# A change to a kernel

A Trainium2 kernel in raw Bass. Each change is traced through the code before it is run; then its result is given, and at the end why.

## The inputs

The reference program's inputs, by name, type and shape:

~~~text
L0_attn_a_x: float32 [4, 1024, 128]
L0_attn_a_W_DQ: float32 [128, 32]
L0_attn_a_W_UQ: float32 [32, 128]
L0_attn_a_W_QR: float32 [32, 64]
L0_attn_a_W_DKV: float32 [128, 32]
L0_attn_a_W_UK: float32 [32, 128]
L0_attn_a_W_UV: float32 [32, 128]
L0_attn_a_W_KR: float32 [128, 4]
L0_attn_a_W_O: float32 [128, 128]
L0_attn_b_Wc_down: float32 [128, 64]
L0_attn_b_Wq_up: float32 [64, 128]
L0_attn_b_Wkv_up: float32 [64, 16]
L0_attn_b_Wc_proj: float32 [128, 128]
L0_ffn_w_gate: int32 [384, 128]
L0_ffn_w_up: int32 [384, 128]
L0_ffn_w_down: int32 [128, 384]
L1_attn_a_Wl: float32 [32, 128]
L1_attn_a_bl: float32 [32]
L1_attn_a_Wb: float32 [32, 128]
L1_attn_a_Wc: float32 [128, 32]
L1_attn_a_Dp: float32 [128]
L1_attn_b_Wq: float32 [128, 128]
L1_attn_b_bq: float32 [128]
L1_attn_b_Wk: float32 [128, 128]
L1_attn_b_bk: float32 [128]
L1_attn_b_Wv: float32 [128, 128]
L1_attn_b_bv: float32 [128]
L1_attn_b_Wa: float32 [1, 128]
L1_attn_b_ba: float32 [1]
L1_attn_b_Wb: float32 [1, 128]
L1_attn_b_bb: float32 [1]
L1_attn_b_Wg: float32 [128, 128]
L1_attn_b_bg: float32 [128]
L1_attn_b_Wo: float32 [128, 128]
L1_attn_b_bo: float32 [128]
L1_ffn_scale: float32 [128]
L1_ffn_gate_w: float32 [16, 128]
L1_ffn_gate_b: float32 [16]
L1_ffn_mlp1_w: float32 [16, 256, 128]
L1_ffn_mlp1_b: float32 [16, 256]
L1_ffn_mlp2_w: float32 [16, 128, 128]
L1_ffn_mlp2_b: float32 [16, 128]
~~~

## The kernel

This version passes the check below. Parts that the changes do not touch are left out, as marked.

~~~python
from contextlib import ExitStack
import numpy as np
import concourse.bass as bass
from concourse import mybir
F32 = mybir.dt.float32
BF16 = mybir.dt.bfloat16
I32 = mybir.dt.int32
ALU = mybir.AluOpType
ACT = mybir.ActivationFunctionType
AX_X = mybir.AxisListType.X
P = 128
B, S, D = 4, 1024, 128
TOK = B * S
NT = TOK // P
TB = S // P
GW = 512
NG = TOK // GW
GT = GW // P
H, DH, DR = 16, 8, 4
HG = H // 4
LAT_A, LAT_B = 32, 64
HID = 384
HC = HID // P
NS = 32
E, TOPK = 16, 4
LN_EPS = 1e-5
NEG = -1.0e30
LOWEST = -3.0e38
# ... lines 29 to 33 left out
class Stage:
# ... lines 35 to 43 left out
    def sb(self, name, shape, dt=F32):
        return self.ctx.enter_context(self.nc.sbuf_tensor(f"{self.name}_{name}", shape, dt))
    def ps(self, name, shape, dt=F32):
        return self.ctx.enter_context(self.nc.psum_tensor(f"{self.name}_{name}", shape, dt))
    def sem(self, name):
        self.sems.append(self.nc.alloc_semaphore(f"{self.name}_{name}"))
        return self.sems[-1]
# ... lines 51 to 70 left out
def norm_stage(nc, name, X, XnT, C, gain=None):
    rms = gain is not None
    with Stage(nc, name) as st:
# ... lines 74 to 87 left out
        s_sum = st.sem("sum")
# ... lines 89 to 95 left out
        s_pow = st.sem("pow")
# ... lines 97 to 181 left out
def gated_mlp(nc, name, X, XnT, C, w_gate, w_up, w_down):
    scale = float(np.float32(1.0 / 127.0))
    with Stage(nc, name) as st:
# ... lines 185 to 203 left out
        weights = ((wgT, gate), (wuT, up), (wdT, down))
# ... lines 205 to 247 left out
        def _(dve):
# ... lines 249 to 251 left out
            for k, (wT, bank) in enumerate(weights):
                dve.wait_ge(s_turn, k + 1)
                src = bank[:, 0, 0:HC, :] if k == 2 else bank[:, 0, 0:HC * P].rearrange("p (c n) -> p c n", c=HC)
# ... lines 255 to 268 left out
SEGMENTS = [[(0, 0, 1024)], [(1, 0, 896), (7, 896, 128)], [(2, 0, 768), (6, 768, 256)],
            [(3, 0, 640), (5, 640, 384)], [(4, 0, 512)]]
NSEG = len(SEGMENTS)
ITS = B * HG
def width(k):
    return sum(w for _, _, w in SEGMENTS[k])
# ... lines 275 to 286 left out
def project_a(nc, name, XnT, C, W, scratch, V):
    with Stage(nc, name) as st:
# ... lines 289 to 296 left out
        NR = H * DR + DR
# ... lines 298 to 319 left out
        s_turned = st.sem("turned")
# ... lines 321 to 326 left out
        rows = (P, P, NR)
        block = st.block()
        @block.sync
        def _(sp):
# ... lines 331 to 336 left out
            with sp.Fori(0, NG // 2) as r:
                for u in range(2):
                    g = r * 2 + u
                    cols = slice(u * GW, (u + 1) * GW)
# ... lines 341 to 411 left out
        def _(act):
# ... lines 413 to 417 left out
            def step(r, u, final=False):
                g = r * 2 + u
                act.wait_ge(s_out[u], 16 * NOUT * (r + 1))
                for w, ready in ((0, s_q), (1, s_k), (2, s_turned)):
                    n = rows[w]
                    src = turned[:, :] if w == 2 else p_qk[:, w, :]
# ... lines 424 to 438 left out
        def _(dve):
# ... lines 440 to 442 left out
            with dve.Fori(0, NG // 2) as r:
                for u in range(2):
                    g = r * 2 + u
                    cols = slice(u * GW, (u + 1) * GW)
# ... lines 447 to 450 left out
                    for w in range(3):
                        n = rows[w]
                        src = turned[:, :] if w == 2 else p_qk[:, w, :]
                        dve.wait_ge(s_p1, g * 3 + w + 1)
                        dve.wait_ge(s_p3, g * 3 + w + 1)
                        dve.tensor_tensor(rest[0:n, w, :], src, parts[0:n, u, w, 0, :], ALU.subtract).then_inc(s_rest, 1)
# ... lines 457 to 459 left out
def attend(nc, name, rows, V, OT, C, scale, load, nload):
    with Stage(nc, name) as st:
        Q = st.sb("Q", [rows, 2, 4, S], BF16)
        K = st.sb("K", [rows, 2, 4, S], BF16)
        Pr = st.sb("Pr", [P, 3, 4, S])
        PR_SLOT = (0, 1, 2, 0, 1, 2, 0, 1, 2, 1)
        ago = [next(a for a in range(1, 2 * NSEG) if PR_SLOT[n - a] == PR_SLOT[n]) for n in range(2 * NSEG)]
        Vs = st.sb("Vs", [P, 2, TB, 4, 32])
        scores = st.ps("scores", [P, 3, S])
        summed = st.ps("summed", [P, S])
        SLOT = (0, 1, 2, 1)
        s_load = [st.sem("load0"), st.sem("load1")]
        s_set = st.sem("set")
        s_vs = st.sem("vs")
        s_scores = st.sem("scores")
        s_exp = st.sem("exp")
        s_clip = st.sem("clip")
        s_mask = st.sem("mask")
        s_sum = st.sem("sum")
        s_ot = st.sem("ot")
        SC0 = 2 * 4 * NSEG
        EX0 = 4
        SU0 = 2 * NSEG
        OT0 = 1
        LAST = ITS // 2 - 1
        block = st.block()
        @block.sync
        def _(sp):
            with sp.Fori(0, ITS // 2) as r:
                for u in range(2):
                    it = r * 2 + u
                    sp.wait_ge(s_scores, it * (4 * NSEG) + SC0 - 4 * NSEG)
                    load(sp, Q, K, it, u, s_load[u])
        @block.gpsimd
        def _(pool):
            pool.memset(Vs[:, :, :, :, :], 0.0).then_inc(s_set, 1)
            pool.wait_ge(s_set, 1)
            pool.memset(Vs[:, :, :, :, DH:DH + 1], 1.0).then_inc(s_set, 1)
            pool.wait_ge(s_set, 2)
            def values(it, u):
                pool.wait_ge(s_sum, it * NSEG + SU0 - NSEG)
                src = V[:, bass.ds(it, 1), :, :].squeeze(1).rearrange("p k (j d) -> p k j d", j=4)
                pool.tensor_copy(Vs[:, u, :, :, 0:DH], src).then_inc(s_vs, 1)
            def iteration(r, u, final=False):
                it = r * 2 + u
                for k in range(NSEG):
                    firsts = [c0 for _, c0, _ in SEGMENTS[k]]
                    n = len(firsts)
                    for j in range(4):
                        pool.wait_ge(s_clip, (it * NSEG + k) * 4 + j + 1)
                        w = Pr[:, PR_SLOT[NSEG * u + k], j, :]
                        if n == 2:
                            w = w.rearrange("p (a n) -> p a n", n=P)[:, 0:firsts[1] // P + 1:firsts[1] // P, :]
                        else:
                            w = w[:, 0:P].rearrange("p (a n) -> p a n", n=P)
                        pool.tensor_tensor(w, w, seen[n], ALU.mult).then_inc(s_mask, 1)
                    if k == 1 and not final:
                        values(it + 1, 1 - u)
# ... lines 518 to 525 left out
        def _(pe):
            def make_scores(it, u, k, j):
                n = it * (4 * NSEG) + (4 * k + j)
                pe.wait_ge(s_exp, n + (3 if j % 2 else 1))
                out = scores[:, SLOT[j], :]
                for kb, c0, w in SEGMENTS[k]:
                    keys = K[:, u, j, kb * P:(kb + 1) * P]
                    at = c0
                    while at < c0 + w:
                        end = min(c0 + w, (at // GW + 1) * GW)
                        q0 = kb * P + at - c0
                        mm = pe.matmul(out[:, at:end], keys, Q[:, u, j, q0:q0 + end - at], start=True, stop=True)
                        at = end
                mm.then_inc(s_scores, 1)
            def pieces(k):
                return [(kb, c0, a, b) for kb, c0, _ in SEGMENTS[k]
                        for a, b in ((kb * P, GW), (max(kb * P, GW), S)) if a < b]
            def sum_values(u, k, some):
                for kb, c0, q0, q1 in some:
                    for j in range(4):
                        mm = pe.matmul(summed[32 * j:32 * j + 32, q0:q1], Vs[:, u, kb, j, :],
                                       Pr[:, PR_SLOT[NSEG * u + k], j, c0 + q0 - kb * P:c0 + q1 - kb * P],
                                       start=(kb == 0), stop=(kb == (3 if q1 == GW else 4)),
                                       skip_group_check=True)
                return mm
            def loads(r, u):
                pe.wait_ge(s_load[u], nload * 16 * (r + 1))
            def group(it, u, k):
                return (it, u, k) if k < NSEG else (it + 1, 1 - u, k - NSEG)
            def iteration(r, u, final=False):
                it = r * 2 + u
                pe.wait_ge(s_vs, it + 1)
                for k in range(NSEG):
                    ahead = None if final and k + 2 >= NSEG else group(it, u, k + 2)
                    if ahead:
                        make_scores(*ahead, 1)
                        make_scores(*ahead, 2)
                    pe.wait_ge(s_mask, (it * NSEG + k) * 4 + 4)
                    if k == 0:
                        pe.wait_ge(s_ot, it + 1)
                    some = pieces(k)
                    cut = (len(some) + 1) // 2 if ago[(NSEG * u + k + 2) % (2 * NSEG)] > 2 else len(some)
                    mm = sum_values(u, k, some[:cut])
                    if cut == len(some):
                        mm.then_inc(s_sum, 1)
                    if ahead:
                        make_scores(*ahead, 3)
                    if k + 3 == NSEG and not final:
                        loads(r + u, 1 - u)
                    if not (final and k + 3 >= NSEG):
                        make_scores(*group(it, u, k + 3), 0)
                    if some[cut:]:
                        sum_values(u, k, some[cut:]).then_inc(s_sum, 1)
            pe.sem_inc(s_scores, SC0)
            pe.sem_inc(s_sum, SU0)
# ... lines 581 to 591 left out
        def _(act):
            act.sem_inc(s_exp, EX0)
            with act.Fori(0, ITS // 2) as r:
                for u in range(2):
                    it = r * 2 + u
                    for k in range(NSEG):
                        act.wait_ge(s_sum, it * NSEG + (k + 1 - ago[NSEG * u + k] + SU0))
                        for j in range(4):
                            n = it * (4 * NSEG) + (4 * k + j)
                            act.wait_ge(s_scores, n + 1 + SC0)
                            w = width(k)
                            act.activation(Pr[:, PR_SLOT[NSEG * u + k], j, 0:w], scores[:, SLOT[j], 0:w], ACT.Exp,
                                           scale=scale).then_inc(s_exp, 1)
        @block.vector
        def _(dve):
            lo, hi = float(np.exp(-CLIP * scale)), float(np.exp(CLIP * scale))
            def clip(it, u, k, heads):
                for j in heads:
                    dve.wait_ge(s_exp, it * (4 * NSEG) + (4 * k + j + 1 + EX0))
                    w = Pr[:, PR_SLOT[NSEG * u + k], j, 0:width(k)]
                    dve.tensor_scalar(w, w, lo, hi, ALU.max, ALU.min).then_inc(s_clip, 1)
            def read_sums(it):
                dve.wait_ge(s_sum, it * NSEG + (NSEG + SU0))
                dve.tensor_copy(OT[:, bass.ds(it, 1), :].squeeze(1), summed[:, :]).then_inc(s_ot, 1)
            def iteration(r, u):
                it = r * 2 + u
                for k in range(2, NSEG):
                    clip(it, u, k, range(4))
                clip(it + 1, 1 - u, 0, range(4))
                clip(it + 1, 1 - u, 1, (0, 1))
                read_sums(it)
                clip(it + 1, 1 - u, 1, (2, 3))
            dve.sem_inc(s_ot, OT0)
# ... lines 625 to 633 left out
def project_out(nc, name, X, OT, C, w_o, scratch):
    with Stage(nc, name) as st:
# ... lines 636 to 653 left out
        def _(sp):
            for j in range(4):
                row = 32 * j + DH
                sp.dma_start(scratch.sums[j:j + 1, :, :], OT[row:row + 1, :, :]).then_inc(s_even, 16)
# ... lines 658 to 660 left out
            src = w_o.rearrange("(g j d) n -> j d g n", g=HG, j=4)
            for j in range(4):
                sp.dma_start(wo[32 * j:32 * j + DH, :, :], src[j]).then_inc(s_w, 16)
# ... lines 664 to 666 left out
            for j in range(4):
                row = 32 * j + DH
                sp.dma_start(OT[row:row + 1, :, :], scratch.sums[j:j + 1, :, :]).then_inc(s_back, 16)
# ... lines 670 to 702 left out
        def _(dve):
# ... lines 704 to 707 left out
            def scale(r, u):
                g = r * 2 + u
                dve.wait_ge(s_y, g + 1)
                for hg in range(HG):
                    dve.wait_ge(s_fac, g * HG + (hg + 1))
                    o = OT[:, bass.ds(r * HG + hg, 1), u * GW:(u + 1) * GW].squeeze(1)
                    dve.tensor_tensor(heads[:, u, hg, :], factor[:, hg, :], o, ALU.mult).then_inc(s_heads, 1)
            def add(r, u):
                g = r * 2 + u
                dve.wait_ge(s_y, g + 3)
                xt = X[:, bass.ds(g * GT, GT), :]
# ... lines 719 to 728 left out
def attention_a(nc, name, X, XnT, C, W):
    scratch = Scratch(nc, name, True)
    with ExitStack() as ctx:
        V = ctx.enter_context(nc.sbuf_tensor(f"{name}_V", [P, ITS, TB, 4 * DH], F32))
        project_a(nc, f"{name}p", XnT, C, W, scratch, V)
        def load(sp, Q, K, it, u, sem):
            one = bass.ds(it, 1)
            for i in range(PARTS):
                qc = scratch.qc[one, i, :, :].squeeze(0).rearrange("(j d) t -> d j t", d=DH)
                qr = scratch.qr[one, i, :, :].squeeze(0).rearrange("(j d) t -> d j t", d=DR)
                kc = scratch.kc[one, :, :, :].squeeze(0).rearrange("i (j d) t -> i d j t", d=DH)
                kr = scratch.kr[one, :, :, :].squeeze(0)
                for m in range(PARTS):
                    a, b = (i * PARTS + m) * DH, QC + (i * PARTS + m) * DR
                    sp.dma_start(Q[a:a + DH, u, :, :], qc).then_inc(sem, 16)
                    sp.dma_start(Q[b:b + DR, u, :, :], qr).then_inc(sem, 16)
                    sp.dma_start(K[a:a + DH, u, :, :], kc[m]).then_inc(sem, 16)
                    sp.dma_start(K[b:b + DR, u, :, :],
                                 kr[m:m + 1].rearrange("i d t -> d i t").to_broadcast([DR, 4, S])).then_inc(sem, 16)
        OT = ctx.enter_context(nc.sbuf_tensor(f"{name}_OT", [P, ITS, S], F32))
        attend(nc, f"{name}s", QC + QR, V, OT, C, float((DH + DR) ** -0.5), load, 4 * PAIRS)
        project_out(nc, f"{name}o", X, OT, C, W['W_O'], scratch)
def project_b(nc, name, XnT, C, W, scratch, V):
    with Stage(nc, name) as st:
        wd = st.sb("wd", [P, LAT_B])
        wq = st.sb("wq", [LAT_B, P])
        wkv = st.sb("wkv", [LAT_B, 2 * DH])
# ... lines 756 to 758 left out
        p_lat = st.ps("p_lat", [LAT_B, GW])
        p_q = st.ps("p_q", [P, GW])
        p_k = st.ps("p_k", [DH, GW])
        p_v = st.ps("p_v", [P, GT, P])
# ... lines 763 to 775 left out
        rows = (P, DH)
# ... lines 777 to 779 left out
        def _(sp):
            for dst, src in ((wd, W['Wc_down']), (wq, W['Wq_up']), (wkv, W['Wkv_up'])):
                sp.dma_start(dst[:, :], src).then_inc(s_w, 16)
            sp.sem_inc(s_out[0], 16 * NOUT)
            sp.sem_inc(s_out[1], 16 * NOUT)
            with sp.Fori(0, NG // 2) as r:
                for u in range(2):
                    g = r * 2 + u
                    cols = slice(u * GW, (u + 1) * GW)
                    sp.wait_ge(s_p3, g * 2 + 4)
                    for hg in range(HG):
                        for w, dram, a, n in ((0, scratch.qc, 4 * DH * hg, 4 * DH), (1, scratch.kc, 0, DH)):
                            dst = dram[bass.ds(r * HG + hg, 1), :, :, cols].squeeze(0).rearrange("i e t -> e i t")
# ... lines 793 to 796 left out
        def _(pool):
            pool.sem_inc(s_p3, 2)
            with pool.Fori(0, NG // 2) as r:
                for u in range(2):
                    g = r * 2 + u
                    for w in range(2):
                        n = rows[w]
# ... lines 804 to 807 left out
        def _(pe):
            pe.wait_ge(s_w, 48)
            pe.sem_inc(s_v, 2)
            with pe.Fori(0, NG // 2) as r:
                for u in range(2):
                    g = r * 2 + u
                    pe.wait_ge(s_lats, g + 1)
                    pe.matmul(p_lat[:, :], wd[:, :], XnT[:, bass.ds(g * GW, GW)], start=True,
                              stop=True).then_inc(s_lat, 1)
                    pe.wait_ge(s_lats, g + 2)
                    pe.wait_ge(s_rest, g * 2 + 2)
                    pe.matmul(p_q[:, :], wq[:, :], lat[:, u, :], start=True, stop=True).then_inc(s_q, 1)
                    pe.matmul(p_k[:, :], wkv[:, 0:DH], lat[:, u, :], start=True, stop=True).then_inc(s_k, 1)
                    pe.wait_ge(s_vout, g + 1)
                    for i in range(GT):
                        mm = pe.matmul(p_v[:, i, 0:DH], lat[:, u, i * P:(i + 1) * P], wkv[:, DH:2 * DH],
                                       start=True, stop=True)
                    mm.then_inc(s_v, 1)
        @block.scalar
        def _(act):
            act.sem_inc(s_lats, 1)
            with act.Fori(0, NG // 2) as r:
                for u in range(2):
                    g = r * 2 + u
                    act.wait_ge(s_lat, g + 1)
                    act.wait_ge(s_v, g + 1)
                    act.copy(lat[:, u, :], p_lat[:, :]).then_inc(s_lats, 1)
                    act.wait_ge(s_out[u], 16 * NOUT * (r + 1))
                    for w, ready in ((0, s_q), (1, s_k)):
                        act.wait_ge(ready, g + 1)
                        act.copy(parts[0:rows[w], u, w, 0, :], banks[w][:, :]).then_inc(s_p1, 1)
                    for w in range(2):
                        n = rows[w]
                        act.wait_ge(s_rest, g * 2 + w + 3)
                        act.copy(parts[0:n, u, w, 1, :], rest[0:n, w, :]).then_inc(s_p2, 1)
        @block.vector
        def _(dve):
            dve.sem_inc(s_rest, 2)
            dve.sem_inc(s_vout, 1)
            with dve.Fori(0, NG // 2) as r:
                for u in range(2):
                    g = r * 2 + u
                    for w in range(2):
                        n = rows[w]
                        dve.wait_ge(s_p1, g * 2 + w + 1)
                        dve.wait_ge(s_p3, g * 2 + w + 1)
                        dve.tensor_tensor(rest[0:n, w, :], banks[w][:, :], parts[0:n, u, w, 0, :],
                                          ALU.subtract).then_inc(s_rest, 1)
                    dve.wait_ge(s_v, g + 3)
# ... lines 857 to 881 stand in the diff
        s_ones = st.sem("ones")
# ... lines 883 to 888 stand in the diff
        s_read = st.sem("read")
        s_top = st.sem("top")
# ... lines 891 to 899 stand in the diff
        @block.sync
        def _(sp):
            def load_rows(it, u):
                load(sp, Qm, Km, it, u, s_loadm[u])
            def send_and_load(it, u):
                load(sp, Q, K, it, u, s_load[u])
                sp.wait_ge(s_split, it * NSTEP + NSTEP)
                sp.dma_start(mx[:, bass.ds(it, 1), :, :].squeeze(1).rearrange("i j (k q) -> (j k) i q", q=P),
                             parts[:, :, :]).then_inc(s_mx, 16)
                sp.wait_ge(s_mx, it * 16 + 16)
                sp.dma_start(Q[QC:QC + PARTS, u, :, :], mx[:, bass.ds(it, 1), :, :].squeeze(1)).then_inc(s_load[u], 16)
            def iteration(r, u, rows_too=True):
                it = r * 2 + u
# ... lines 913 to 919 stand in the diff
            sp.wait_ge(s_rows, NUNIT)
            load_rows(2, 0)
            sp.wait_ge(s_ones, 1)
            send_and_load(0, 0)
            with sp.Fori(0, LAST - 1) as r:
                iteration(r, 0)
                iteration(r, 1)
            iteration(LAST - 1, 0)
            iteration(LAST - 1, 1, rows_too=False)
            iteration(LAST, 0, rows_too=False)
        @block.gpsimd
# ... lines 931 to 995 stand in the diff
                it = r * 2 + u
                units = iter(range(NUNIT if rows_too else 0))
# ... lines 998 to 1038 stand in the diff
            for it in range(2):
                pe.wait_ge(s_loadm[it], nload * 16)
                if it:
                    turn(0)
                    turned_is_read(0)
# ... lines 1044 to 1051 stand in the diff
            iteration(LAST, 0, rows_too=False)
# ... lines 1053 to 1099 stand in the diff
                    dve.tensor_copy(parts[:, i, :], src[:, :]).then_inc(s_split, 1)
                    if i < PARTS - 1:
                        dve.wait_ge(s_split, it * NSTEP + (2 * i + 2))
                        dve.tensor_tensor(rest[:, :], src[:, :], parts[:, i, :], ALU.subtract).then_inc(s_split, 1)
                        src = rest
            def iteration(r, u):
                it = r * 2 + u
# ... lines 1107 to 1113 stand in the diff
            with dve.Fori(0, LAST) as r:
                iteration(r, 0)
                iteration(r, 1)
            dve.wait_ge(s_mx, 16 * (ITS - 1))
            split(ITS - 1)
def attention_b(nc, name, X, XnT, C, W):
    scratch = Scratch(nc, name, False)
    with ExitStack() as ctx:
        V = ctx.enter_context(nc.sbuf_tensor(f"{name}_V", [P, ITS, TB, DH], F32))
        project_b(nc, f"{name}p", XnT, C, W, scratch, V)
        def load(sp, Q, K, it, u, sem):
            one = bass.ds(it, 1)
            kc = scratch.kc[one, :, :, :].squeeze(0)
            for i in range(PARTS):
                qc = scratch.qc[one, i, :, :].squeeze(0).rearrange("(j d) t -> d j t", d=DH)
                for m in range(PARTS):
                    a = (i * PARTS + m) * DH
                    sp.dma_start(Q[a:a + DH, u, :, :], qc).then_inc(sem, 16)
                    sp.dma_start(K[a:a + DH, u, 0, :], kc[m]).then_inc(sem, 16)
        OT = ctx.enter_context(nc.sbuf_tensor(f"{name}_OT", [P, ITS, S], F32))
        attend_shared(nc, f"{name}s", V, OT, C, float(DH ** -0.5), load, 2 * PAIRS, scratch.mx)
        project_out(nc, f"{name}o", X, OT, C, W['Wc_proj'], scratch)
def recurrence(nc, name, X, XnT, C, W):
    with Stage(nc, name) as st:
        wl = st.sb("wl", [NS, 2, P])
        wlT = st.sb("wlT", [P, 2, NS])
        wc = st.sb("wc", [P, B, NS])
        wcT = st.sb("wcT", [P, P])
        bl = st.sb("bl", [P, 1])
        dp = st.sb("dp", [P, 1])
        diag = st.sb("diag", [P, P])
        lam = st.sb("lam", [P, S])
        states = st.sb("states", [P, S])
        p_w = st.ps("p_w", [P, GW])
        z = st.ps("z", [P, S])
        bu = st.ps("bu", [P, S])
        y = st.ps("y", [P, 2, GT, P])
        s_w = st.sem("w")
        s_turn = st.sem("turn")
        s_wT = st.sem("wT")
        s_z = st.sem("z")
        s_bu = st.sem("bu")
        s_lam = st.sem("lam")
        s_scan = st.sem("scan")
        s_y = st.sem("y")
        s_res = st.sem("res")
        block = st.block()
        @block.sync
        def _(sp):
# ... lines 1163 to 1169 left out
        def _(pe):
            pe.wait_ge(s_w, 16 * (3 + 2 * B))
            for k in range(2):
                pe.transpose(p_w[:, k * NS:(k + 1) * NS], wl[:, k, :], C["ident"][0:NS, 0:NS])
            pe.transpose(p_w[:, P:2 * P], wc[:, :, :], C["ident"][:, :]).then_inc(s_turn, 1)
            pe.wait_ge(s_wT, 3)
            for k, (dst, sem) in enumerate(((z, s_z), (bu, s_bu))):
                for half in range(2):
                    for b in range(B):
                        cols = slice(half * GW, (half + 1) * GW)
                        t0 = b * S + half * GW
                        mm = pe.matmul(dst[b * NS:(b + 1) * NS, cols], wlT[:, k, :], XnT[:, t0:t0 + GW],
# ... lines 1182 to 1184 left out
            for g in range(NG):
# ... lines 1186 to 1188 left out
                for i in range(GT):
                    t = g * GT + i
                    at = (t % TB) * P
                    pe.matmul(y[:, g % 2, i, :], states[b * NS:(b + 1) * NS, at:at + P],
# ... lines 1193 to 1200 left out
        def _(dve):
# ... lines 1202 to 1204 left out
            dve.tensor_scalar(diag[:, :], C["ident"][:, :], dp[:, 0:1], None, ALU.mult).then_inc(s_wT, 1)
            dve.wait_ge(s_bu, 1)
            dve.wait_ge(s_lam, 1)
            dve.tensor_tensor_scan(states[:, :], lam[:, :], bu[:, :], 0.0, ALU.mult, ALU.add).then_inc(s_scan, 1)
# ... lines 1209 to 1215 left out
class Experts:
    def __init__(self, nc, ctx):
        def sb(n, shape, dt=F32):
            return ctx.enter_context(nc.sbuf_tensor(f"experts_{n}", shape, dt))
# ... lines 1220 to 1226 left out
def load_experts(nc, name, C, W, EX):
    with Stage(nc, name) as st:
# ... lines 1229 to 1231 left out
        turned = st.ps("turned", [P, 2, GT, P])
        small = st.ps("small", [P, 2 * E])
# ... lines 1234 to 1238 left out
        NB = 2 * E // GT
        block = st.block()
        @block.sync
        def _(sp):
# ... lines 1243 to 1247 left out
            sp.dma_start(EX.gb[:, :], W['gate_b'].rearrange("(o e) -> o e", o=1).to_broadcast([P, E])).then_inc(s_w, 16)
        @block.tensor
        def _(pe):
            pe.wait_ge(s_w, 96)
            pe.transpose(small[:, 0:E], b1raw[:, :].rearrange("e (i s) -> e s i", s=2)[:, 0, :], C["ident"][0:E, 0:E])
            pe.transpose(small[:, E:2 * E], gw[:, :], C["ident"][0:E, 0:E]).then_inc(s_small, 1)
# ... lines 1254 to 1261 left out
        def _(dve):
# ... lines 1263 to 1265 left out
            dve.tensor_copy(EX.pick[:, :, :], C["pick_row"][:, :].rearrange("k (e o) -> k e o", o=1)
                            .to_broadcast([96, E, P])).then_inc(s_zero, 1)
        @block.scalar
        def _(act):
            for n in range(NB):
# ... lines 1271 to 1273 left out
                act.copy(dst[:, e:e + GT, :], turned[:, n % 2, :, :]).then_inc(s_out, 1)
def route(nc, name, XnT, C, EX, routeT, routes_b):
    with Stage(nc, name) as st:
# ... lines 1277 to 1289 left out
        s_far = st.sem("far")
# ... lines 1291 to 1294 left out
        s_four = st.sem("four")
        s_left = st.sem("left")
        s_diff = st.sem("diff")
        s_exp = st.sem("exp")
# ... lines 1299 to 1320 left out
        def _(act):
            act.wait_ge(s_diff, 1)
            act.activation(weight[:, :, :], diff[:, :, :], ACT.Exp).then_inc(s_exp, 1)
            for half in range(2):
# ... lines 1325 to 1327 left out
                act.copy(routeT[:, half * TOK // 2:(half + 1) * TOK // 2], turned[:, :]).then_inc(s_whole, 1)
        @block.vector
        def _(dve):
# ... lines 1331 to 1347 left out
            dve.wait_ge(s_exp, 1)
            dve.tensor_tensor(kept[:, :, :], weight[:, :, :], taken[:, :, :], ALU.mult).then_inc(s_step, 1)
            dve.wait_ge(s_step, 2)
            dve.reduce_sum(total[:, :], kept[:, :, :], AX_X).then_inc(s_step, 1)
# ... lines 1352 to 1354 left out
            dve.tensor_tensor(routes[:, :, :], kept[:, :, :], spread(inv[:, :], E), ALU.mult).then_inc(s_step, 1)
            dve.wait_ge(s_clear, 1)
            for half in range(2):
                cols = slice(half * TOK // 2, (half + 1) * TOK // 2)
                dve.wait_ge(s_whole, half + 1)
                src = routeT[:, cols]
                base = half * (PARTS + 2)
                for i in range(PARTS):
# ... lines 1363 to 1365 left out
                    dve.tensor_copy(part, src).then_inc(s_part, 1)
                    if i < PARTS - 1:
                        dve.wait_ge(s_part, base + 2 * i + 1)
                        dve.tensor_tensor(rest[:, i % 2, :], src, part, ALU.subtract).then_inc(s_part, 1)
                        src = rest[:, i % 2, :]
def experts(nc, name, X, XnT, C, EX, routeT, routes_b):
    with Stage(nc, name) as st:
# ... lines 1373 to 1428 left out
        def _(act):
            with act.Fori(0, NG // 2) as r:
                for u in range(2):
                    g = r * 2 + u
                    act.wait_ge(s_y, g * E + E)
                    act.copy(r_slot[:, u, :], routeT[:, bass.ds(g * GW, GW)]).then_inc(s_rs, 1)
# ... lines 1435 to 1440 left out
        def _(dve):
# ... lines 1442 to 1447 left out
            def weigh(g, e):
# ... lines 1449 to 1452 left out
                dve.scalar_tensor_tensor(out=hidden[:, e % 2, :], in0=glu[:, e % 2, :], scalar=LIMIT + 1.0,
                                         in1=r_all[:, e % 2, :], op0=ALU.mult, op1=ALU.mult).then_inc(s_hid, 1)
# ... lines 1455 to 1484 left out
def delta_project(nc, name, XnT, C, W, Kt, Vt, Gt, qT, wo, cols):
    with Stage(nc, name) as st:
# ... lines 1487 to 1514 left out
        s_sum = st.sem("sum")
# ... lines 1516 to 1624 left out
def delta_invert(nc, name, C, Kt, cols, TT, WT, LT):
    LANES = 4
    with Stage(nc, name) as st:
        def lanes(n):
            return [st.sb(f"{n}{v}", [P, B, P]) for v in range(LANES)]
        kn, kb, kT, kbT, mt, prod = map(lanes, ("kn", "kb", "kT", "kbT", "mt", "prod"))
# ... lines 1631 to 1645 left out
        def mask(n):
            return C[n][:, :].rearrange("p (o n) -> p o n", o=1).to_broadcast([P, B, P])
# ... lines 1648 to 1658 left out
                    pool.tensor_tensor(lad[v][:, :, :], mask("after"), scalars(cols["la"], c), ALU.mult).then_inc(s_in[v], 1)
# ... lines 1660 to 1663 left out
                    pool.tensor_tensor(bgk[v][:, :, :], kb[v][:, :, :], scalars(cols["upto"], c), ALU.mult).then_inc(s_in[v], 1)
                    pool.wait_ge(s_dve[v], r * N_DVE + (1 + N_DVE))
                    pool.tensor_tensor(chunk(LT, c), chunk(LT, c), mask("upto"), ALU.mult).then_inc(s_up, 1)
# ... lines 1667 to 1751 left out
                    dve.tensor_tensor(xt[v][:, :, :], mask("ident"), xt[v][:, :, :], ALU.subtract).then_inc(s_dve[v], 1)
# ... lines 1753 to 1769 left out
        Ss = st.sb("S", [P, B, P])
# ... lines 1771 to 1806 left out
                    pool.tensor_tensor(kd[:, u, :, :], chunk(Kt, c), scalars(cols["after"], c), ALU.mult).then_inc(s_in, 1)
# ... lines 1808 to 1866 left out
                    dve.tensor_tensor(o1[:, :, :], p_o1[:, :, :], scalars(cols["upto"], c), ALU.mult).then_inc(s_dve, 1)
# ... lines 1868 to 1926 left out
def delta_rule(nc, name, X, XnT, C, W):
    with ExitStack() as ctx:
        def sb(n, shape):
            return ctx.enter_context(nc.sbuf_tensor(f"{name}_{n}", shape, F32))
        cols = {n: sb(n, [P, NT]) for n in ("la", "beta", "inv", "upto", "after", "whole")}
        wo = sb("wo", [P, P])
        Kt, Vt, Gt = (sb(n, [P, NT, P]) for n in ("K", "V", "G"))
# ... lines 1934 to 1950 left out
def constants():
    p = np.arange(P)
    keys, queries = p[:, None], p[None, :]
# ... lines 1954 to 1972 left out
def build(nc, I, consts, out):
    with ExitStack() as ctx:
        X = ctx.enter_context(nc.sbuf_tensor("X", [P, NT, D], F32))
        C = {n: ctx.enter_context(nc.sbuf_tensor(f"c_{n}", list(a.shape), F32)) for n, a in consts.items()
             if n not in ("cos", "sin")}
# ... lines 1978 to 1982 left out
        for n, s in enumerate(STAGES):
# ... lines 1984 to 1996 left out
            if s == "m":
# ... lines 1998 to 2002 left out
                with nc.sbuf_tensor(f"routeT{n}", [E, TOK], F32) as routeT, \
                        nc.sbuf_tensor(f"routes{n}", [96, TOK], BF16) as routes_b:
# ... lines 2005 to 2031 left out
~~~

## The check

Each version is built for the chip and then run in the instruction-level simulator with its race detector on. The run must end, and the outputs must be finite and agree with the reference within bounds. A version can fail by a data race, a semaphore race, a deadlock, NaN or inf, wrong values, a read of memory that it has not written, or a refusal by the build. The simulator fills memory that was never written with NaN and refuses most reads of bytes that still belong to an earlier tile.

## Change 1, to the kernel above

~~~diff
--- before.py
+++ after.py
@@ -857,25 +857,41 @@
                     dst = V[:, bass.ds(r * HG, HG), u * GT:(u + 1) * GT, :]
                     src = p_v[:, :, 0:DH].rearrange("p (o i) e -> p o i e", o=1).to_broadcast([P, HG, GT, DH])
                     dve.tensor_copy(dst, src).then_inc(s_vout, 1)
-ROW_UNITS = [[(7, 0, 4)], [(7, 4, 4)], [(6, 0, 4)], [(6, 4, 3), (0, 0, 1)], [(5, 0, 4)],
-             [(5, 4, 2), (1, 0, 2)], [(4, 0, 4)], [(4, 4, 1), (2, 0, 3)], [(3, 0, 4)]]
-NUNIT = 4 * len(ROW_UNITS)
+FAR_ROWS = [[(7, 0, 4)], [(6, 0, 4)], [(5, 0, 4)], [(4, 0, 4)],
+            [(7, 4, 3), (5, 4, 1)], [(6, 4, 2), (2, 0, 2)], [(3, 0, 3), (1, 0, 1)]]
+NUNIT = TB + 4 * len(FAR_ROWS)
+NEAR, SPLIT_QUAD = (0, 3), 2
+BLOCKS = [[(k, k * P, P) for k in range(4)],
+          [(0, 128, 384), (2, 384, 128)],
+          [(1, 256, 256), (5, 768, 256)],
+          [(k, k * P, P) for k in range(4, 8)],
+          [(4, 640, 384), (6, 896, 128)],
+          [(0, 512, 512)], [(1, 512, 512)], [(2, 512, 512)], [(3, 512, 512)]]
+NB = len(BLOCKS)
+SUM_ORDER = [[(1, 0), (1, 1)], [(2, 0)], [(0, m) for m in range(4)], [(4, 0), (4, 1)], [(2, 1), (5, 0)],
+             [(3, m) for m in range(4)], [(6, 0)], [(7, 0)], [(8, 0)]]
+LAST_SUM = [max(p for p in range(NB) for q, _ in SUM_ORDER[p] if q == i) for i in range(NB)]
+LOW_SUMS = 3
+SUM_LAG = 2
 def attend_shared(nc, name, V, OT, C, scale, load, nload, mx):
     with Stage(nc, name) as st:
         Q = st.sb("Q", [QC + PARTS, 2, 4, S], BF16)
         K = st.sb("K", [QC + PARTS, 2, 1, S], BF16)
         Qm = st.sb("Qm", [QC, 2, 4, S], BF16)
         Km = st.sb("Km", [QC, 2, 1, S], BF16)
-        Pr = st.sb("Pr", [P, 2, 4, S])
-        Vs = st.sb("Vs", [P, 2, TB, 1, 32])
-        top = st.sb("top", [P, 4, TB, 2])
+        NPR = 6
+        Pr = st.sb("Pr", [P, NPR, 4, GW])
+        Vs = st.sb("Vs", [P, 2, TB, 32])
+        keep = st.sb("keep", [P, P])
+        top = st.sb("top", [P, 4, TB, 3])
         M = st.sb("M", [P, 4 * TB])
         neg = st.sb("neg", [4 * TB, P])
         rest = st.sb("rest", [4 * TB, P])
         parts = st.sb("parts", [4 * TB, PARTS, P], BF16)
-        scores = st.ps("scores", [P, 2, S])
-        summed = st.ps("summed", [P, S])
-        rows = st.ps("rows", [P, 2, GW])
+        scores = st.ps("scores", [P, 2, 2, GW])
+        summed = st.ps("summed", [P, GW])
+        NR = 3
+        rows = st.ps("rows", [P, NR, GW])
         s_load = [st.sem("load0"), st.sem("load1")]
         s_loadm = [st.sem("loadm0"), st.sem("loadm1")]
         s_set = st.sem("set")
@@ -883,6 +899,7 @@
         s_vs = st.sem("vs")
         s_scores = st.sem("scores")
         s_exp = st.sem("exp")
+        s_mask = st.sem("mask")
         s_sum = st.sem("sum")
         s_ot = st.sem("ot")
         s_rows = st.sem("rows")
@@ -891,9 +908,9 @@
         s_turned = st.sem("turned")
         s_split = st.sem("split")
         s_mx = st.sem("mx")
-        SC0 = 2 * 4 * NSEG
+        SC0 = 4 * NB
         EX0 = 2
-        SU0 = 2 * NSEG
+        SU0 = NB
         NSTEP = 2 * PARTS
         LAST = ITS // 2 - 1
         block = st.block()
@@ -913,7 +930,7 @@
                 if rows_too:
                     sp.wait_ge(s_rows, it * NUNIT + 2 * NUNIT)
                     load_rows(it + 3, 1 - u)
-                sp.wait_ge(s_scores, it * (4 * NSEG) + SC0)
+                sp.wait_ge(s_scores, it * (2 * NB) + SC0)
                 send_and_load(it + 1, 1 - u)
             load_rows(0, 0)
             load_rows(1, 1)
@@ -931,65 +948,87 @@
         def _(pool):
             pool.memset(K[:, :, :, :], 1.0).then_inc(s_ones, 1)
             pool.memset(top[:, :, :, :], LOWEST).then_inc(s_top, 1)
-            pool.memset(Vs[:, :, :, :, :], 0.0).then_inc(s_set, 1)
+            pool.memset(Vs[:, :, :, :], 0.0).then_inc(s_set, 1)
             pool.wait_ge(s_set, 1)
-            pool.memset(Vs[:, :, :, :, DH:DH + 1], 1.0).then_inc(s_set, 1)
+            pool.memset(Vs[:, :, :, DH:DH + 1], 1.0).then_inc(s_set, 1)
             pool.wait_ge(s_set, 2)
+            pool.tensor_scalar(keep[:, :], C["upto"][:, :], -LOWEST, None, ALU.mult).then_inc(s_set, 1)
+            pool.wait_ge(s_set, 3)
+            allowed = keep[:, :].rearrange("p (a n) -> p a n", a=1).to_broadcast([P, 8, P])
             with pool.Fori(0, ITS // 2) as r:
                 for u in range(2):
                     it = r * 2 + u
-                    pool.wait_ge(s_sum, it * NSEG + SU0 - NSEG)
-                    src = V[:, bass.ds(it, 1), :, :].squeeze(1).rearrange("p k (j d) -> p k j d", j=1)
-                    pool.tensor_copy(Vs[:, u, :, :, 0:DH], src).then_inc(s_vs, 1)
+                    def mask(i):
+                        for h in range(2):
+                            pool.wait_ge(s_exp, it * (2 * NB) + (2 * i + h + 1 + EX0))
+                            w = Pr[:, (NB * u + i) % NPR, 2 * h:2 * h + 2, :].rearrange("p k (j n) -> p (k j) n", n=P)
+                            pool.tensor_tensor(w, w, allowed, ALU.min).then_inc(s_mask, 1)
+                    pool.wait_ge(s_sum, it * NB + SU0 - NB)
+                    src = V[:, bass.ds(it, 1), :, :].squeeze(1)
+                    pool.tensor_copy(Vs[:, u, :, 0:DH], src).then_inc(s_vs, 1)
+                    for i in NEAR:
+                        mask(i)
         @block.tensor
         def _(pe):
-            def make_scores(it, u, k, j):
-                n = it * (4 * NSEG) + (4 * k + j)
-                pe.wait_ge(s_exp, n + 1)
-                out = scores[:, j % 2, :]
-                for kb, c0, w in SEGMENTS[k]:
-                    keys = K[:, u, 0, kb * P:(kb + 1) * P]
-                    at = c0
-                    while at < c0 + w:
-                        end = min(c0 + w, (at // GW + 1) * GW)
-                        q0 = kb * P + at - c0
-                        mm = pe.matmul(out[:, at:end], keys, Q[:, u, j, q0:q0 + end - at], start=True, stop=True)
-                        if at == c0:
-                            mm = pe.matmul(out[:, at:at + P], C["ident_b"][:, :], C["neg_kq_b"][:, :],
-                                           start=False, stop=True, skip_group_check=True)
-                        at = end
+            def make_scores(it, u, i, h):
+                pe.wait_ge(s_exp, it * (2 * NB) + (2 * i + h + 1))
+                if i in NEAR:
+                    for m in (2 * h, 2 * h + 1):
+                        kb, q0, w = BLOCKS[i][m]
+                        mm = pe.matmul(scores[:, h, m % 2, :], K[:, u, 0, kb * P:(kb + 1) * P], Q[:, u, :, q0:q0 + w],
+                                       start=True, stop=True)
+                else:
+                    at = 0
+                    for kb, q0, w in BLOCKS[i]:
+                        for j in (2 * h, 2 * h + 1):
+                            mm = pe.matmul(scores[:, h, j % 2, at:at + w], K[:, u, 0, kb * P:(kb + 1) * P],
+                                           Q[:, u, j, q0:q0 + w], start=True, stop=True)
+                        at += w
                 mm.then_inc(s_scores, 1)
             def make_rows(it, u, c):
-                j, unit = c // len(ROW_UNITS), ROW_UNITS[c % len(ROW_UNITS)]
                 pe.wait_ge(s_read, it * NUNIT + (c + 1))
-                at = 0
-                for qb, kb, n in unit:
-                    end = at + n * P
-                    mm = pe.matmul(rows[:, c % 2, at:end], Qm[:, u, j, qb * P:(qb + 1) * P],
-                                   Km[:, u, 0, kb * P:(kb + n) * P], start=True, stop=True)
-                    if kb + n == qb + 1:
-                        mm = pe.matmul(rows[:, c % 2, end - P:end], C["ident_b"][:, :], C["neg_qk_b"][:, :],
-                                       start=False, stop=True, skip_group_check=True)
-                    at = end
+                if c < TB:
+                    for j in range(4):
+                        pe.matmul(rows[:, c % NR, j * P:(j + 1) * P], Qm[:, u, j, c * P:(c + 1) * P],
+                                  Km[:, u, 0, c * P:(c + 1) * P], start=(j == 0), stop=False, skip_group_check=True)
+                    far = C["neg_qk_b"][:, :].rearrange("p (a n) -> p a n", a=1).to_broadcast([P, 4, P])
+                    mm = pe.matmul(rows[:, c % NR, :], C["ident_b"][:, :], far, start=False, stop=True,
+                                   skip_group_check=True)
+                else:
+                    j, unit = (c - TB) % 4, FAR_ROWS[(c - TB) // 4]
+                    at = 0
+                    for qb, kb, n in unit:
+                        end = at + n * P
+                        mm = pe.matmul(rows[:, c % NR, at:end], Qm[:, u, j, qb * P:(qb + 1) * P],
+                                       Km[:, u, 0, kb * P:(kb + n) * P], start=True, stop=True)
+                        at = end
                 mm.then_inc(s_rows, 1)
             def turn(it):
                 pe.wait_ge(s_top, it + 2)
-                pe.transpose(rows[0:4 * TB, 1, 0:P], M[:, :], C["ident"][:, :]).then_inc(s_turned, 1)
+                pe.transpose(rows[0:4 * TB, NR - 1, 0:P], M[:, :], C["ident"][:, :]).then_inc(s_turned, 1)
             def turned_is_read(it):
                 pe.wait_ge(s_split, it * NSTEP + 1)
-            def pieces(k):
-                return [(kb, c0, a, b) for kb, c0, _ in SEGMENTS[k]
-                        for a, b in ((kb * P, GW), (max(kb * P, GW), S)) if a < b]
-            def sum_values(u, k, some, some_rows):
-                for n, (kb, c0, q0, q1) in enumerate(some):
-                    if n:
+            def sum_values(it, u, p, some_rows):
+                for i in sorted({q for q, _ in SUM_ORDER[p]}):
+                    if i in NEAR:
+                        pe.wait_ge(s_mask, it * 4 + (2 + 2 * NEAR.index(i)))
+                    else:
+                        pe.wait_ge(s_exp, it * (2 * NB) + (2 * i + 2 + EX0))
+                if p in (0, LOW_SUMS):
+                    pe.wait_ge(s_ot, it * 2 + (1 if p == 0 else 2))
+                if p == 0:
+                    pe.wait_ge(s_vs, it + 1)
+                for n, (i, m) in enumerate(SUM_ORDER[p]):
+                    if n and n == len(SUM_ORDER[p]) // 2:
                         some_rows(1)
+                    kb, q0, w = BLOCKS[i][m]
+                    at = sum(x[2] for x in BLOCKS[i][:m])
                     for j in range(4):
-                        mm = pe.matmul(summed[32 * j:32 * j + 32, q0:q1], Vs[:, u, kb, 0, :],
-                                       Pr[:, (u + k) % 2, j, c0 + q0 - kb * P:c0 + q1 - kb * P],
-                                       start=(kb == 0), stop=(kb == (3 if q1 == GW else 4)),
-                                       skip_group_check=True)
-                return mm
+                        slot = (NB * u + i) % NPR
+                        pr = Pr[:, slot, m, j * P:(j + 1) * P] if i in NEAR else Pr[:, slot, j, at:at + w]
+                        mm = pe.matmul(summed[32 * j:32 * j + 32, q0 % GW:q0 % GW + w], Vs[:, u, kb, :], pr,
+                                       start=(n == 0 and p in (0, LOW_SUMS)), stop=True, skip_group_check=True)
+                mm.then_inc(s_sum, 1)
             def loads(r, u):
                 pe.wait_ge(s_load[u], (nload + 1) * 16 * (r + 1))
             def iteration(r, u, final=False, rows_too=True):
@@ -998,41 +1037,28 @@
                 def some_rows(n):
                     for _ in range(n):
                         c = next(units, None)
+                        if c == 0:
+                            pe.wait_ge(s_loadm[u], nload * 16 * (r + 2))
+                        if c == NR - 1:
+                            turned_is_read(it + 1)
                         if c is not None:
                             make_rows(it + 2, u, c)
-                pe.wait_ge(s_vs, it + 1)
-                for k in range(NSEG):
-                    ahead = (it, u, k + 1) if k + 1 < NSEG else (it + 1, 1 - u, 0)
-                    scored = k + 1 < NSEG or not final
+                for p in range(NB):
+                    i = p + SUM_LAG
+                    ahead = (it, u, i) if i < NB else (it + 1, 1 - u, i - NB)
+                    scored = i < NB or not final
+                    if i == NB and scored:
+                        loads(r + u, 1 - u)
                     if scored:
-                        if k + 1 == NSEG:
-                            loads(r + u, 1 - u)
                         make_scores(*ahead, 0)
-                        some_rows(1 if k else 0)
-                        make_scores(*ahead, 1)
-                    if k == 0 and not final:
+                    if p == 0 and not final:
                         turn(it + 1)
-                    some_rows(1 if k else 0)
-                    pe.wait_ge(s_exp, (it * NSEG + k) * 4 + 4 + EX0)
-                    if k == 0:
-                        pe.wait_ge(s_ot, it + 1)
-                        if rows_too:
-                            pe.wait_ge(s_loadm[u], nload * 16 * (r + 2))
-                            turned_is_read(it + 1)
-                    some = pieces(k)
-                    cut = (len(some) + 1) // 2
-                    mm = sum_values(u, k, some[:cut], some_rows)
-                    some_rows(2)
-                    if scored:
-                        make_scores(*ahead, 2)
-                    if some[cut:]:
-                        some_rows(1)
-                        mm = sum_values(u, k, some[cut:], some_rows)
-                    mm.then_inc(s_sum, 1)
                     some_rows(1)
                     if scored:
-                        make_scores(*ahead, 3)
+                        make_scores(*ahead, 1)
                     some_rows(1)
+                    sum_values(it, u, p, some_rows)
+                    some_rows(2 if len(SUM_ORDER[p]) == 1 else 1)
                 some_rows(NUNIT)
             pe.sem_inc(s_scores, SC0)
             pe.sem_inc(s_sum, SU0)
@@ -1044,8 +1070,9 @@
                 for c in range(NUNIT):
                     make_rows(it, it, c)
             loads(0, 0)
-            for j in range(4):
-                make_scores(0, 0, 0, j)
+            for i in range(SUM_LAG):
+                for h in range(2):
+                    make_scores(0, 0, i, h)
             with pe.Fori(0, LAST) as r:
                 iteration(r, 0)
                 iteration(r, 1)
@@ -1053,47 +1080,56 @@
             iteration(LAST, 1, final=True, rows_too=False)
         @block.scalar
         def _(act):
-            def weights(it, u, k):
-                act.wait_ge(s_sum, it * NSEG + (k - 1 + SU0))
-                for j in range(4):
-                    act.wait_ge(s_scores, it * (4 * NSEG) + (4 * k + j + 1 + SC0))
-                    w = width(k)
-                    act.activation(Pr[:, (u + k) % 2, j, 0:w], scores[:, j % 2, 0:w], ACT.Exp,
+            def weights(it, u, i):
+                before = LAST_SUM[(i - NPR) % NB] + 1 - (NB if i < NPR else 0)
+                act.wait_ge(s_sum, it * NB + (before + SU0))
+                for h in range(2):
+                    act.wait_ge(s_scores, it * (2 * NB) + (2 * i + h + 1 + SC0))
+                    act.activation(Pr[:, (NB * u + i) % NPR, 2 * h:2 * h + 2, :], scores[:, h, :, :], ACT.Exp,
                                    scale=scale).then_inc(s_exp, 1)
-            def iteration(r, u, final=False):
-                it = r * 2 + u
-                for k in range(1, NSEG):
-                    weights(it, u, k)
+            def keep_sums(it, p, cols):
+                act.wait_ge(s_sum, it * NB + (p + SU0))
+                act.copy(OT[:, bass.ds(it, 1), cols].squeeze(1), summed[:, :]).then_inc(s_ot, 1)
+            def iteration(it, u, final=False):
+                for i in range(SUM_LAG, NB):
+                    weights(it, u, i)
+                    if i == LOW_SUMS + SUM_LAG - 1:
+                        keep_sums(it, LOW_SUMS, slice(0, GW))
                 if not final:
-                    weights(it + 1, 1 - u, 0)
-                act.wait_ge(s_sum, it * NSEG + (NSEG + SU0))
-                act.copy(OT[:, bass.ds(it, 1), :].squeeze(1), summed[:, :]).then_inc(s_ot, 1)
+                    for i in range(SUM_LAG):
+                        weights(it + 1, 1 - u, i)
+                keep_sums(it, NB, slice(GW, S))
             act.sem_inc(s_exp, EX0)
             act.sem_inc(s_ot, 1)
-            weights(0, 0, 0)
+            for i in range(SUM_LAG):
+                weights(0, 0, i)
             with act.Fori(0, LAST) as r:
-                iteration(r, 0)
-                iteration(r, 1)
-            iteration(LAST, 0)
-            iteration(LAST, 1, final=True)
+                iteration(r * 2, 0)
+                iteration(r * 2 + 1, 1)
+            iteration(ITS - 2, 0)
+            iteration(ITS - 1, 1, final=True)
         @block.vector
         def _(dve):
             def maxima(it):
                 dve.wait_ge(s_top, it + 1)
                 for c in range(NUNIT):
-                    j, unit = c // len(ROW_UNITS), ROW_UNITS[c % len(ROW_UNITS)]
                     dve.wait_ge(s_rows, it * NUNIT + (c + 1))
-                    at = 0
-                    for qb, kb, n in unit:
-                        end = at + n * P
-                        ins = dve.reduce_max(top[:, j, qb, kb // 4:kb // 4 + 1], rows[:, c % 2, at:end], AX_X)
-                        at = end
+                    if c < TB:
+                        ins = dve.reduce_max(top[:, :, c, 0], rows[:, c % NR, :].rearrange("p (j n) -> p j n", j=4),
+                                             AX_X)
+                    else:
+                        j, unit = (c - TB) % 4, FAR_ROWS[(c - TB) // 4]
+                        at = 0
+                        for qb, kb, n in unit:
+                            end = at + n * P
+                            ins = dve.reduce_max(top[:, j, qb, kb // 4 + 1:kb // 4 + 2], rows[:, c % NR, at:end], AX_X)
+                            at = end
                     ins.then_inc(s_read, 1)
-                dve.wait_ge(s_read, it * NUNIT + (NUNIT + 2))
+                dve.wait_ge(s_read, it * NUNIT + (NUNIT + NR))
                 dve.reduce_max(M[:, :], top[:, :, :, :].rearrange("p j k b -> p (j k) b"), AX_X).then_inc(s_top, 1)
             def split(it):
                 dve.wait_ge(s_turned, it + 1)
-                dve.tensor_scalar(neg[:, :], rows[0:4 * TB, 1, 0:P], -1.0, None, ALU.mult).then_inc(s_split, 1)
+                dve.tensor_scalar(neg[:, :], rows[0:4 * TB, NR - 1, 0:P], -1.0, None, ALU.mult).then_inc(s_split, 1)
                 src = neg
                 for i in range(PARTS):
                     dve.wait_ge(s_split, it * NSTEP + (2 * i + 1))
@@ -1107,7 +1143,7 @@
                 dve.wait_ge(s_mx, it * 16 + 16)
                 split(it + 1)
                 maxima(it + 2)
-            dve.sem_inc(s_read, 2)
+            dve.sem_inc(s_read, NR)
             maxima(0)
             split(0)
             maxima(1)
~~~

### Trace

1. Hunks in order.
 - Tables: `FAR_ROWS`, `NUNIT` = 8+28 = 36, `BLOCKS` with `NB` = 9, `SUM_ORDER`, `LAST_SUM`.
 - Buffers: `Pr` gets 6 slots of [4, 512], `keep` is new, `top` gets 3 columns, `scores` is [2,2,512], `summed` is [512], `rows` has 3 slots.
 - Semaphores: `s_mask` is new. `SC0` = 36, `SU0` = 9, `s_read` starts at 3.
 - SP: the `s_scores` wait is restated.
 - Pool: mask by `ALU.min` on blocks 0 and 3.
 - PE: score blocks, row units, `turn`, sums and loop order.
 - ACT: `weights` and two `keep_sums` per trip. DVE: `maxima` and `split`.

2. Space. PSUM takes 4 banks for `scores`, 1 for `summed` and 3 for `rows`, exactly 8. Each matmul writes at most 512 fp32, one bank. SBUF per partition: Q 16, K 4, Qm 16, Km 4, Pr 48, Vs 2, V 4, OT 64 KiB and about 2.5 KiB of small tiles, near 160 KiB. `attend` in the passing code holds 16+16+48+8+16+64 = 168 KiB beside the same globals, so the new stage is smaller.

3. Do the blocks cover the causal triangle once? kb0: 0-127, 128-511, 512-1023. kb1: 128-255, 256-511, 512-1023. kb2: 256-383, 384-511, 512-1023. kb3: 384-511, 512-1023. kb4: 512-639, 640-1023. kb5: 640-767, 768-1023. kb6: 768-895, 896-1023. kb7: 896-1023. Every non-near block fills 512 columns, so the activation reads no unwritten columns. Near block: `scores[:, h, m % 2, :]` lands in `Pr[..., 2h + m%2, ...]`, which is m, and the sum reads `Pr[:, slot, m, j*P...]`. The layouts agree.

4. Sums and written bits. Places 0-2 hold (1,0),(1,1),(2,0) and the diagonal block 0, all below query 512. Places 3-8 hold the upper half. At place 0, `start` writes 128-511 of each quadrant and clears the bank's bits there. Columns 0-127 first arrive at place 2 with clear bits and are overwritten, the others add. Place 3 starts on local 128-511; (5,0) at place 4 then overwrites 0-127 and adds elsewhere. The Trainium skill's PSUM page states this per-column behaviour and a clear per bank and quadrant. Each j has its own quadrant, so the four starts do not erase one another.

5. `Pr` slot reuse. `LAST_SUM` = [2,0,4,5,3,4,6,7,8]. The slot is (9u+i)%6; since 18 is a multiple of 6 it matches the global block number mod 6. The previous occupant is six blocks back. Waits beyond `it*9+9`: i=0: -3, 1: -5, 2: -4, 3: -2, 4: -1, 5: 0, 6: 3, 7: 1, 8: 5. Each is exactly the count after that occupant's last sum; block 2, read at places 1 and 4, uses 4. The pool's min on an old slot is ordered too, because its sum waited on `s_mask`.

6. Can these waits lock against PE? PE at place p makes block p+2, whose h needs score half n-2 exponentiated, so at most block p+1. Block 6 needs 3 sums and is first demanded at p=5, with 5 issued. Block 8 needs 5, demanded at p=7. Block 0 of the next trip needs 6 of this one, demanded at p=8. Block 5 needs all of the previous trip, demanded at p=4. No cycle. The sums need blocks 1; 2; 0; 4; 2 and 5; 3; 6; 7; 8, all already made by their place.

7. `scores` banks. `make_scores` waits `s_exp >= it*18 + 2i+h+1` with `EX0` = 2, so exp n-2, the last reader of the same h pair, has finished. For n=0 and 1 the preset meets it. ACT waits n+1+36 against `SC0` = 36.

8. `summed` hand-over. Low copy: ACT waits 12 for it=0 after block 4, raising `s_ot` to 2; PE at place 3 waits `it*2+2`. High copy: waits 18, raising `s_ot` to 3; the next place 0 waits 3. PE cannot write during either read. ACT runs the next trip's blocks 0 and 1 before the high copy; those need only earlier sums. At it=15 the final flag skips them and the copy still follows.

9. Pool. `Vs` copy waits `s_sum >= it*9`, meaning trips through it-2 are summed, the last users of that u. Mask waits on exp n plus `EX0`; PE waits `it*4+2` for block 0 and `it*4+4` for block 3. Mask 0 and mask 3 are issued before the next trip's `Vs` wait. `keep` is written, then waited for through `s_set` 3. Operands are fp32 SBUF, [P,8,128] on each side. `C["upto"]` exists, as `mask("upto")` uses it; its definition is left out, but its use on `LT` fits keys on partitions. Unmasked weights pass min against 3e38, masked ones become 0.

10. Could masked weights overflow? The score mask before exp is gone, and the row maximum still excludes later keys, so a masked exp may be large. Even inf gives 0 under min, not NaN as a product would. Whether the check objects to a transient inf, and whether the data reach it, is not printed.

11. Row units. The far list covers qb7 keys 0-3 and 4-6, qb6 0-3 and 4-5, qb5 0-3 and 4, qb4 0-3, qb3 0-2, qb2 0-1, qb1 0. Diagonals are units 0-7. Columns 1 and 2 of `top` are `kb // 4 + 1`; unused ones stay `LOWEST`. In a diagonal unit only j=0 starts; j=1-3 hit clear bits and overwrite, and the 512-wide mask then adds on set bits. 36 is divisible by 3, so c%3 continues across trips; `s_read` preset 3 makes unit c wait for c-3. `M` waits for all 36.

12. Is bank 2 safe for `turn`? `turn(it+1)` waits `s_top >= it+3`, after every unit of it+1 was read. It is issued at p=0 before unit 0. Units 0 and 1 use banks 0 and 1; unit 2 first runs `turned_is_read(it+1)`. DVE does `split(it+1)` before `maxima(it+2)`, needing `s_mx` 16(it+1), already met by the load PE waited on before making trip it's scores. In the prologue `turn(0)` and its wait precede row set 1. The moved `s_loadm` wait sits at unit 0, the first reader of that buffer.

13. SP. Trip it waits `s_scores >= it*18+36`, so trips through it-1 are scored; Q[1-u] was last read by it-1. PE's `loads(r+u, 1-u)` now precedes block 0 of it+1 at p=7. `split(it+1)` needs only the p=0 turn. For it=14, `turn(15)` still runs and DVE's tail splits it; it=15 is final.

14. Weighing. Nothing printed leads to a race, a cycle or a wrong column. The riskiest new access is ACT overwriting the rotating `Pr` slot, closed by `act.wait_ge(s_sum, it * NB + (before + SU0))`. The residual doubts are transient overflow before the min, and the builder's view of the 3-D moving operands against flat outputs. The forecast is a pass.

Verdict before the run: it passes the check (chance of passing: 83 in 100).

### Result

The version was refused by the build.

~~~text
AssertionError: tensor_tensor on nc.gpsimd: min with in0 dt.float32, in1 dt.float32 and out dt.float32 has no Pool-engine datapath: with a floating-point out the Pool engine runs only pow, or add, subtract and mult on floating-point inputs (neuron-cc: NCC_IBIR766 "the Pool engine only supports pow/add/subtract/mult for float TensorTensor", or NCC_IXCG966 / NCC_IXCG083 when in0 is a 32- or 64-bit integer); use nc.vector.tensor_tensor
  line 1170, in attention_b: attend_shared(nc, f"{name}s", V, OT, C, float(DH ** -0.5), load, 2 * PAIRS, scratch.mx)
  line 947, in attend_shared: @block.gpsimd
  line 970, in _: mask(i)
  line 965, in mask: pool.tensor_tensor(w, w, allowed, ALU.min).then_inc(s_mask, 1)
~~~

## Trying a fix

The message refuses `pool.tensor_tensor(w, w, allowed, ALU.min)`: with fp32 inputs and output, the Pool engine runs only pow, add, subtract and mult. Change 1 added that line and removed the score mask that PE added for query-key blocks; steps 9 and 10 checked only its operands and values. A product with 0 and 1 would build, but an unclipped masked weight that exp takes to inf would give NaN. The minimum can move to DVE, which has it, with a wait for `keep` and an order free of cycles. PE issues unit 2 after `split(it + 1)` and block 3's scores only afterwards, so block 3 cannot be masked before that split. Place 5 waits for that mask after unit 21, so DVE must not wait for unit 22 first.

~~~diff
--- before.py
+++ after.py
@@ -954,19 +954,10 @@
             pool.wait_ge(s_set, 2)
             pool.tensor_scalar(keep[:, :], C["upto"][:, :], -LOWEST, None, ALU.mult).then_inc(s_set, 1)
-            pool.wait_ge(s_set, 3)
-            allowed = keep[:, :].rearrange("p (a n) -> p a n", a=1).to_broadcast([P, 8, P])
             with pool.Fori(0, ITS // 2) as r:
                 for u in range(2):
                     it = r * 2 + u
-                    def mask(i):
-                        for h in range(2):
-                            pool.wait_ge(s_exp, it * (2 * NB) + (2 * i + h + 1 + EX0))
-                            w = Pr[:, (NB * u + i) % NPR, 2 * h:2 * h + 2, :].rearrange("p k (j n) -> p (k j) n", n=P)
-                            pool.tensor_tensor(w, w, allowed, ALU.min).then_inc(s_mask, 1)
                     pool.wait_ge(s_sum, it * NB + SU0 - NB)
                     src = V[:, bass.ds(it, 1), :, :].squeeze(1)
                     pool.tensor_copy(Vs[:, u, :, 0:DH], src).then_inc(s_vs, 1)
-                    for i in NEAR:
-                        mask(i)
         @block.tensor
         def _(pe):
@@ -1111,7 +1102,16 @@
         @block.vector
         def _(dve):
-            def maxima(it):
+            dve.wait_ge(s_set, 3)
+            allowed = keep[:, :].rearrange("p (a n) -> p a n", a=1).to_broadcast([P, 8, P])
+            def mask(it, u, i):
+                for h in range(2):
+                    dve.wait_ge(s_exp, it * (2 * NB) + (2 * i + h + 1 + EX0))
+                    w = Pr[:, (NB * u + i) % NPR, 2 * h:2 * h + 2, :].rearrange("p k (j n) -> p (k j) n", n=P)
+                    dve.tensor_tensor(w, w, allowed, ALU.min).then_inc(s_mask, 1)
+            def maxima(it, near=None):
                 dve.wait_ge(s_top, it + 1)
                 for c in range(NUNIT):
+                    if near and c in (0, 12):
+                        near(NEAR[c // 12])
                     dve.wait_ge(s_rows, it * NUNIT + (c + 1))
                     if c < TB:
@@ -1143,5 +1143,5 @@
                 dve.wait_ge(s_mx, it * 16 + 16)
                 split(it + 1)
-                maxima(it + 2)
+                maxima(it + 2, lambda i: mask(it, u, i))
             dve.sem_inc(s_read, NR)
             maxima(0)
@@ -1153,4 +1153,7 @@
             dve.wait_ge(s_mx, 16 * (ITS - 1))
             split(ITS - 1)
+            for u in range(2):
+                for i in NEAR:
+                    mask(ITS - 2 + u, u, i)
 def attention_b(nc, name, X, XnT, C, W):
     scratch = Scratch(nc, name, False)
~~~

DVE takes the minimum, and `s_mask` still rises by four a trip in the order PE expects. Block 0 is masked after the split, block 3 after twelve units; PE needs only units 0 and 1 read to finish block 3's scores. The tail masks trips 14 and 15 after `split(ITS - 1)`. The new risk is a cycle between DVE and PE, which these counts exclude. The refusal came before the PE block was built, so a hidden shape fault remains possible. Chance of passing: 77 in 100.

The patched version produced NaN or inf.

~~~text
NonfiniteError: dt.float32@attn2s_scores_set:[[2048, 128], [1, 1024]]_acted has 1653 nonfinite elements, 1.261138916015625%
~~~

### A second try, on top of the first

The first fault is gone: the version builds and runs, and a second one that the refusal hid now shows. The message puts 1653 nonfinite values, 1.26 percent, in what ACT computes from `attn2s_scores`; 1024 columns over 128 partitions are one pair `scores[:, h, :, :]`, so `weights` made them. It names no block. Blocks 0 and 3 likely did: change 1 dropped the `neg_kq_b` matmul, while row maxima still exclude later keys, so a masked score can exceed its query's maximum and overflow in exp, the doubt of step 10. The later minimum cannot help, because the check already objects to the exp result. A repair must lower masked scores before ACT reads them. PE can add `neg_kq_b` to all four heads, as the row units do with `neg_qk_b`.

~~~diff
--- before.py
+++ after.py
@@ -967,6 +967,9 @@
                     for m in (2 * h, 2 * h + 1):
                         kb, q0, w = BLOCKS[i][m]
-                        mm = pe.matmul(scores[:, h, m % 2, :], K[:, u, 0, kb * P:(kb + 1) * P], Q[:, u, :, q0:q0 + w],
-                                       start=True, stop=True)
+                        pe.matmul(scores[:, h, m % 2, :], K[:, u, 0, kb * P:(kb + 1) * P], Q[:, u, :, q0:q0 + w],
+                                  start=True, stop=True)
+                        later = C["neg_kq_b"][:, :].rearrange("p (a n) -> p a n", a=1).to_broadcast([P, 4, P])
+                        mm = pe.matmul(scores[:, h, m % 2, :], C["ident_b"][:, :], later, start=False, stop=True,
+                                       skip_group_check=True)
                 else:
                     at = 0
~~~

Each diagonal bank gets its 512 scores with `start=True`, then the mask on set bits, before the increment that ACT waits for. Masked scores fall far below the row maximum, so exp gives 0, and the minimum on DVE becomes a harmless second guard. No wait, count or buffer changes. The remaining risk is that the nonfinite values came from another block or a wrong maximum, or that later blocks hide a further fault. Chance of passing: 84 in 100.

The patched version passed the check.

The run confirms both repairs for the check, though the patched version was not run on a chip. The added matmul touches only blocks 0 and 3, so the nonfinite values came from there. The patch cures the refusal and the overflow. It gives up masking only after exp and masking on Pool. The DVE minimum, with `keep` and `s_mask`, is now a second guard. The values of `neg_kq_b` and `upto` are set in lines that are left out; that both mark later keys is read from their names and uses. Step 9 had also checked the waits around the minimum, not only its operands and values.

## Why change 1 failed

The build decides by operation, input and output dtypes and engine, while tracing the Pool block, so no wait or schedule matters. The check further wants every exp result finite, even one that a later minimum would turn into 0. Before the change one instruction kept both rules: PE added `neg_kq_b` through `C["ident_b"]` to the scores, so exp saw masked scores already low and Pool had nothing to mask.

On a chip. The build refuses this version, so no program exists and nothing reaches a chip.

The trace in hindsight. Step 9 went wrong. It checked "operands are fp32 SBUF, [P,8,128] on each side", which covers dtype, memory and shape, and took it for granted that Pool can execute `ALU.min`. The operation itself was not tested against the engine.

The printed code gave reason to stop. The Pool `tensor_tensor` lines printed outside the change, as in `attend` and `delta_invert`, use `ALU.mult`, and the clamp with `ALU.max, ALU.min` is issued by `dve`. That pattern raises the question but does not prove the rule.

Step 10 asked the right question about a transient inf and left it open. The first try's run answered it: the check objects, and the data reach it. That try knew of the inf, since it rejected a product because of it, and its forecast still left it out. Step 14 named the `Pr` slot as the riskiest access; its doubt about 3-D moving operands came to nothing, since the patched version keeps them and passes. The waits of step 5 and the 8 banks of step 2 hold.

To carry over. When a change adds an elementwise instruction on Pool, check the ALU operation together with the input and output dtypes, besides memory, shape and semaphores. By this build's message, a Pool `tensor_tensor` with a floating-point output runs only pow, or add, subtract and mult on floating-point inputs, not `min`. When a mask moves from before an exp to after it, ask whether the unmasked exp stays finite: this check also refuses an inf that a later instruction would remove.
